# First phase of the kernel: regrouped input layernorm batches, moved vector-engine layernorm and weight preparation, and adjusted TensorE filler matmuls

A Trainium2 kernel in raw Bass, reviewed for correctness before it was run.

## The reference

~~~python
import numpy as np
import jax
import jax.numpy as jnp
def _softmax(x, axis=-1):
    return jax.nn.softmax(x, axis=axis)
def _gelu(x):
    return jax.nn.gelu(x, approximate=True)
def _silu(x):
    return jax.nn.silu(x)
def _sigmoid(x):
    return jax.nn.sigmoid(x)
def _layernorm(x, axis=-1, eps=1e-05):
    m = jnp.mean(x, axis=axis, keepdims=True)
    v = jnp.var(x, axis=axis, keepdims=True)
    return (x - m) / jnp.sqrt(v + eps)
def _scatter_add(tgt, idx, src, axis=0):
    return tgt.at[idx].add(src)
def _segment_sum(src, seg, n):
    return jax.ops.segment_sum(src, seg, n)
kernel_name = 'mk_adj_ffn_d2_adj_r2_33fd1d'
def setup_inputs(seed: int=0):
    np.random.seed(seed)
    _w = jnp.asarray
    def _rec_inputs():
        import jax
        import jax.numpy as jnp
        _gk = jax.random.key(seed)
        x = -0.0002928 + 1 * jax.random.normal(jax.random.fold_in(_gk, 1), (128, 64, 128), jnp.float32)
        _a = jax.random.bernoulli(jax.random.fold_in(_gk, 2), 0.125, (128, 64, 64))
        _a = jnp.logical_or(_a, jnp.swapaxes(_a, -1, -2))
        _a = jnp.logical_or(_a, jnp.eye(64, dtype=bool))
        _af = _a.astype(jnp.float32)
        _af = _af * jax.random.uniform(jax.random.fold_in(_gk, 3), (128, 64, 64), jnp.float32, 0.05, 1)
        adj = _af
        return (x, adj)
    x, adj = _rec_inputs()
    def _L0_gnn_setup():
        import jax, jax.numpy as jnp
        import numpy as np
        key = jax.random.key(seed)
        k1, k2, k3, k4 = jax.random.split(key, 4)
        B, N, F_in, F_out = (8, 1024, 128, 128)
        x = jax.random.normal(k1, (B, N, F_in), dtype=jnp.float32)
        adj = jax.random.uniform(k2, (B, N, N), dtype=jnp.float32)
        stdv = 1.0 / np.sqrt(F_out)
        weight = jax.random.uniform(k3, (F_in, F_out), dtype=jnp.float32, minval=-stdv, maxval=stdv)
        bias = jax.random.uniform(k4, (F_out,), dtype=jnp.float32, minval=-stdv, maxval=stdv)
        return {'x': x, 'adj': adj, 'weight': weight, 'bias': bias}
    _L0_gnn_all = _L0_gnn_setup()
    _L0_gnn_in = {k: v for k, v in _L0_gnn_all.items() if k in ('weight', 'bias')}
    del _L0_gnn_all
    def _L0_ffn_setup():
        import jax, jax.numpy as jnp
        import numpy as np
        B, T, C = (64, 192, 128)
        NH, NKV = (4, 2)
        HD = C // NH
        NREP = NH // NKV
        NE, TOPK = (8, 2)
        HID = int(8 / 3 * C)
        EPS_RMS = 1e-06
        def _rope_tables(t_len):
            inv_freq = 1.0 / 10000.0 ** (np.arange(0, HD, 2, dtype=np.float32) / HD)
            t = np.arange(t_len, dtype=np.float32)
            freqs = np.outer(t, inv_freq)
            emb = np.concatenate([freqs, freqs], axis=-1)
            return (jnp.asarray(np.cos(emb)), jnp.asarray(np.sin(emb)))
        def _rotate_half(x):
            h = x.shape[-1] // 2
            return jnp.concatenate([-x[..., h:], x[..., :h]], axis=-1)
        def _rmsnorm(v, w):
            return v * jax.lax.rsqrt(jnp.mean(v * v, axis=-1, keepdims=True) + EPS_RMS) * w
        key = jax.random.key(seed)
        ks = jax.random.split(key, 10)
        s = lambda k, shape: jax.random.normal(k, shape, jnp.float32) * 0.02
        return {'x': jax.random.normal(ks[0], (B, T, C), jnp.float32), 'ln1_w': jnp.ones((C,), jnp.float32), 'ln2_w': jnp.ones((C,), jnp.float32), 'wq': s(ks[1], (NH * HD, C)), 'wk': s(ks[2], (NKV * HD, C)), 'wv': s(ks[3], (NKV * HD, C)), 'wo': s(ks[4], (C, C)), 'router_w': s(ks[5], (NE, C)), 'w1': s(ks[6], (NE, HID, C)), 'w2': s(ks[7], (NE, C, HID)), 'w3': s(ks[8], (NE, HID, C))}
    _L0_ffn_all = _L0_ffn_setup()
    _L0_ffn_in = {k: v for k, v in _L0_ffn_all.items() if k in ('ln1_w', 'ln2_w', 'wq', 'wk', 'wv', 'wo', 'router_w', 'w1', 'w2', 'w3')}
    del _L0_ffn_all
    def _L1_gnn_setup():
        import jax, jax.numpy as jnp
        import numpy as np
        B, N, C_IN, C_OUT = (8, 1024, 128, 128)
        key = jax.random.key(seed)
        k1, k2, k3 = jax.random.split(key, 3)
        x = jax.random.normal(k1, (B, N, C_IN), dtype=jnp.float32)
        adj = jax.random.uniform(k2, (B, N, N), dtype=jnp.float32)
        limit = float(np.sqrt(6.0 / (C_IN + C_OUT)))
        weight = jax.random.uniform(k3, (C_IN, C_OUT), minval=-limit, maxval=limit, dtype=jnp.float32)
        bias = jnp.zeros((C_OUT,), dtype=jnp.float32)
        return {'x': x, 'adj': adj, 'weight': weight, 'bias': bias}
    _L1_gnn_all = _L1_gnn_setup()
    _L1_gnn_in = {k: v for k, v in _L1_gnn_all.items() if k in ('weight', 'bias')}
    del _L1_gnn_all
    def _L1_ffn_setup():
        import jax, jax.numpy as jnp
        import numpy as np
        E, D, H, TOP_K = (6, 128, 128, 2)
        ROUTER_H = D // 2
        key = jax.random.key(seed)
        ks = jax.random.split(key, 12)
        s = 1.0 / np.sqrt(D)
        sh = 1.0 / np.sqrt(H)
        sr = 1.0 / np.sqrt(ROUTER_H)
        return {'features': jax.random.normal(ks[0], (8, 2048, D), dtype=jnp.float32), 'router_w1': jax.random.uniform(ks[1], (D, ROUTER_H), jnp.float32, -s, s), 'router_b1': jnp.zeros((ROUTER_H,), jnp.float32), 'router_w2': jax.random.uniform(ks[2], (ROUTER_H, E), jnp.float32, -sr, sr), 'router_b2': jnp.zeros((E,), jnp.float32), 'expert_w1': jax.random.uniform(ks[3], (E, D, H), jnp.float32, -s, s), 'expert_b1': jnp.zeros((E, H), jnp.float32), 'expert_w2': jax.random.uniform(ks[4], (E, H, H), jnp.float32, -sh, sh), 'expert_b2': jnp.zeros((E, H), jnp.float32), 'expert_w3': jax.random.uniform(ks[5], (E, H, D), jnp.float32, -sh, sh), 'expert_b3': jnp.zeros((E, D), jnp.float32)}
    _L1_ffn_all = _L1_ffn_setup()
    _L1_ffn_in = {k: v for k, v in _L1_ffn_all.items() if k in ('router_w1', 'router_b1', 'router_w2', 'router_b2', 'expert_w1', 'expert_b1', 'expert_w2', 'expert_b2', 'expert_w3', 'expert_b3')}
    del _L1_ffn_all
    return {'x': x, 'adj': adj, 'L0_gnn_weight': _L0_gnn_in['weight'], 'L0_gnn_bias': _L0_gnn_in['bias'], 'L0_ffn_ln1_w': _L0_ffn_in['ln1_w'], 'L0_ffn_ln2_w': _L0_ffn_in['ln2_w'], 'L0_ffn_wq': _L0_ffn_in['wq'], 'L0_ffn_wk': _L0_ffn_in['wk'], 'L0_ffn_wv': _L0_ffn_in['wv'], 'L0_ffn_wo': _L0_ffn_in['wo'], 'L0_ffn_router_w': _L0_ffn_in['router_w'], 'L0_ffn_w1': _L0_ffn_in['w1'], 'L0_ffn_w2': _L0_ffn_in['w2'], 'L0_ffn_w3': _L0_ffn_in['w3'], 'L1_gnn_weight': _L1_gnn_in['weight'], 'L1_gnn_bias': _L1_gnn_in['bias'], 'L1_ffn_router_w1': _L1_ffn_in['router_w1'], 'L1_ffn_router_b1': _L1_ffn_in['router_b1'], 'L1_ffn_router_w2': _L1_ffn_in['router_w2'], 'L1_ffn_router_b2': _L1_ffn_in['router_b2'], 'L1_ffn_expert_w1': _L1_ffn_in['expert_w1'], 'L1_ffn_expert_b1': _L1_ffn_in['expert_b1'], 'L1_ffn_expert_w2': _L1_ffn_in['expert_w2'], 'L1_ffn_expert_b2': _L1_ffn_in['expert_b2'], 'L1_ffn_expert_w3': _L1_ffn_in['expert_w3'], 'L1_ffn_expert_b3': _L1_ffn_in['expert_b3']}
def reference(x, adj, L0_gnn_weight, L0_gnn_bias, L0_ffn_ln1_w, L0_ffn_ln2_w, L0_ffn_wq, L0_ffn_wk, L0_ffn_wv, L0_ffn_wo, L0_ffn_router_w, L0_ffn_w1, L0_ffn_w2, L0_ffn_w3, L1_gnn_weight, L1_gnn_bias, L1_ffn_router_w1, L1_ffn_router_b1, L1_ffn_router_w2, L1_ffn_router_b2, L1_ffn_expert_w1, L1_ffn_expert_b1, L1_ffn_expert_w2, L1_ffn_expert_b2, L1_ffn_expert_w3, L1_ffn_expert_b3):
    import jax
    import jax.numpy as jnp
    def _L0_gnn_ref(x, adj, weight, bias):
        import jax, jax.numpy as jnp
        import numpy as np
        support = jnp.einsum('bni,io->bno', x, weight)
        out = jnp.einsum('bnm,bmo->bno', adj, support)
        return out + bias
    def _L0_ffn_ref(x, ln1_w, ln2_w, wq, wk, wv, wo, router_w, w1, w2, w3):
        import jax, jax.numpy as jnp
        import numpy as np
        B, T, C = (64, 192, 128)
        NH, NKV = (4, 2)
        HD = C // NH
        NREP = NH // NKV
        NE, TOPK = (8, 2)
        HID = int(8 / 3 * C)
        EPS_RMS = 1e-06
        def _rope_tables(t_len):
            inv_freq = 1.0 / 10000.0 ** (np.arange(0, HD, 2, dtype=np.float32) / HD)
            t = np.arange(t_len, dtype=np.float32)
            freqs = np.outer(t, inv_freq)
            emb = np.concatenate([freqs, freqs], axis=-1)
            return (jnp.asarray(np.cos(emb)), jnp.asarray(np.sin(emb)))
        def _rotate_half(x):
            h = x.shape[-1] // 2
            return jnp.concatenate([-x[..., h:], x[..., :h]], axis=-1)
        def _rmsnorm(v, w):
            return v * jax.lax.rsqrt(jnp.mean(v * v, axis=-1, keepdims=True) + EPS_RMS) * w
        Bx, Tx, Cx = x.shape
        h = _rmsnorm(x, ln1_w)
        q = (h @ wq.T).reshape(Bx, Tx, NH, HD).transpose(0, 2, 1, 3)
        k = (h @ wk.T).reshape(Bx, Tx, NKV, HD).transpose(0, 2, 1, 3)
        v = (h @ wv.T).reshape(Bx, Tx, NKV, HD).transpose(0, 2, 1, 3)
        cos, sin = _rope_tables(Tx)
        cos, sin = (cos[None, None], sin[None, None])
        q = q * cos + _rotate_half(q) * sin
        k = k * cos + _rotate_half(k) * sin
        k = jnp.repeat(k, NREP, axis=1)
        v = jnp.repeat(v, NREP, axis=1)
        scores = jnp.einsum('bhtd,bhsd->bhts', q, k) / jnp.sqrt(jnp.float32(HD))
        causal = jnp.tril(jnp.ones((Tx, Tx), dtype=bool))
        scores = jnp.where(causal[None, None], scores, jnp.float32(-1e+30))
        att = jax.nn.softmax(scores, axis=-1)
        y = jnp.einsum('bhts,bhsd->bhtd', att, v).transpose(0, 2, 1, 3).reshape(Bx, Tx, Cx)
        x = x + y @ wo.T
        flat = _rmsnorm(x, ln2_w).reshape(-1, Cx)
        probs = jax.nn.softmax(flat @ router_w.T, axis=-1)
        tp, ti = jax.lax.top_k(probs, TOPK)
        tp = tp / (jnp.sum(tp, axis=-1, keepdims=True) + 1e-09)
        weights = jnp.sum(tp[..., None] * jax.nn.one_hot(ti, NE, dtype=flat.dtype), axis=1)
        out = jnp.zeros_like(flat)
        for e in range(NE):
            hh = jax.nn.silu(flat @ w1[e].T) * (flat @ w3[e].T)
            out = out + weights[:, e:e + 1] * (hh @ w2[e].T)
        return x + out.reshape(Bx, Tx, Cx)
    def _L1_gnn_ref(x, adj, weight, bias):
        import jax, jax.numpy as jnp
        import numpy as np
        B, N, C_IN, C_OUT = (8, 1024, 128, 128)
        d_inv_sqrt = (jnp.sum(adj, axis=-1) + 1e-05) ** (-0.5)
        adj_norm = d_inv_sqrt[..., :, None] * adj * d_inv_sqrt[..., None, :]
        support = jnp.einsum('bni,io->bno', x, weight)
        return jnp.einsum('bnm,bmo->bno', adj_norm, support) + bias
    def _L1_ffn_ref(features, router_w1, router_b1, router_w2, router_b2, expert_w1, expert_b1, expert_w2, expert_b2, expert_w3, expert_b3):
        import jax, jax.numpy as jnp
        import numpy as np
        E, D, H, TOP_K = (6, 128, 128, 2)
        ROUTER_H = D // 2
        rh = jax.nn.relu(features @ router_w1 + router_b1)
        expert_logits = jax.nn.softmax(rh @ router_w2 + router_b2, axis=-1)
        top_w, top_i = jax.lax.top_k(expert_logits, TOP_K)
        routing_weights = jax.nn.softmax(top_w, axis=-1)
        h1 = jax.nn.relu(jnp.einsum('bsd,edh->bseh', features, expert_w1) + expert_b1)
        h2 = jax.nn.relu(jnp.einsum('bseh,ehf->bsef', h1, expert_w2) + expert_b2)
        expert_out = jnp.einsum('bsef,efo->bseo', h2, expert_w3) + expert_b3
        sel = jnp.take_along_axis(expert_out, top_i[:, :, :, None], axis=2)
        combined = jnp.sum(sel * routing_weights[..., None], axis=2)
        return combined
    x = x + _L0_gnn_ref(_layernorm(x, axis=-1), adj, L0_gnn_weight, L0_gnn_bias)
    x = x + _L0_ffn_ref(_layernorm(x, axis=-1), L0_ffn_ln1_w, L0_ffn_ln2_w, L0_ffn_wq, L0_ffn_wk, L0_ffn_wv, L0_ffn_wo, L0_ffn_router_w, L0_ffn_w1, L0_ffn_w2, L0_ffn_w3)
    x = x + _L1_gnn_ref(_layernorm(x, axis=-1), adj, L1_gnn_weight, L1_gnn_bias)
    x = x + _L1_ffn_ref(_layernorm(x, axis=-1), L1_ffn_router_w1, L1_ffn_router_b1, L1_ffn_router_w2, L1_ffn_router_b2, L1_ffn_expert_w1, L1_ffn_expert_b1, L1_ffn_expert_w2, L1_ffn_expert_b2, L1_ffn_expert_w3, L1_ffn_expert_b3)
    return x
_drawn_inputs = setup_inputs
def setup_inputs(seed=0):
    import zlib
    import numpy as np
    out = dict(_drawn_inputs(seed))
    spreads = {'L0_ffn_ln1_w': (1.0, 0.6),
     'L0_ffn_ln2_w': (1.0, 0.6),
     'L1_gnn_bias': (0.0, 0.8),
     'L1_ffn_router_b1': (0.0, 0.426),
     'L1_ffn_router_b2': (0.0, 0.546),
     'L1_ffn_expert_b1': (0.0, 2.0),
     'L1_ffn_expert_b2': (0.0, 2.0),
     'L1_ffn_expert_b3': (0.0, 1.584)}
    factors = {'L0_ffn_wq': 8.0,
     'L0_ffn_wk': 8.0,
     'L0_ffn_wv': 5.906,
     'L0_ffn_wo': 5.829,
     'L0_ffn_router_w': 8.0,
     'L0_ffn_w1': 8.0,
     'L0_ffn_w2': 8.0,
     'L0_ffn_w3': 8.0,
     'L1_ffn_expert_w1': 3.129,
     'L1_ffn_expert_w2': 2.718}
    for name, (base, spread) in spreads.items():
        noise = np.random.default_rng([zlib.crc32(name.encode()), seed]).standard_normal(out[name].shape)
        drawn = base * np.exp(spread * noise) if base else spread * noise
        out[name] = jnp.asarray(drawn.astype(out[name].dtype))
    for name, factor in factors.items():
        out[name] = (out[name] * factor).astype(out[name].dtype)
    return out
~~~

## The kernel before

This version passed the check below.

Parts that the change does not touch are left out, as marked.

~~~python
from contextlib import ExitStack
import numpy as np
import concourse.bass as bass
from concourse import mybir
P = 128
NB, NN, C = 128, 64, 128
TOK = NB * NN
TG = 4
GT = TG * P
NG = TOK // GT
GR = GT // NN
NH, HD = 4, 32
NE0, HID = 8, 341
HIDP = HID + 1
KC = 3
NE1, RH = 6, 64
R = 2 * P
MB = TOK // R
REG = MB + 1
DUM = NE0 * REG
NBLK = (2 * TOK + NE0 * (R - 1)) // R
NDUM = NE0
ROWS = (DUM + NDUM) * R
C_ID, C_COS, C_SIN, C_MASK = 0, 128, 192, 256
C_TRI, C_ONE, C_IOTA, C_BASE = 320, 448, 576, 584
C_POS, C_JS, C_TRI8 = 593, 595, 595 + MB
LEAD, LOOPED = 16, 60
C_N = C_TRI8 + 64
def constants():
# ... lines 30 to 35 left out
    c[:, C_COS:C_COS + NN] = np.tile(np.cos(emb).T, (NH, 1))
    c[:, C_SIN:C_SIN + NN] = np.tile((np.sin(emb) * sign).T, (NH, 1))
# ... lines 38 to 58 left out
def build(nc, x, adj_t, gnn0_w, gnn0_b, ln1, ln2, wqkv, wo, router0, w13, w2, gnn1_w, gnn1_b,
# ... lines 60 to 62 left out
    ALU, ACT, AX = mybir.AluOpType, mybir.ActivationFunctionType, mybir.AxisListType
    V, S, T, G = nc.vector, nc.scalar, nc.tensor, nc.gpsimd
    SCALE = float(HD) ** -0.5
    slots_in = nc.dram_tensor("slots_in", (ROWS, C), f32, kind="Internal").ap()
    deg_dram = nc.dram_tensor("deg_dram", (TOK,), f32, kind="Internal").ap()
    slots_out = nc.dram_tensor("slots_out", (NBLK * R, C), f32, kind="Internal").ap()
    gates_dram = [nc.dram_tensor(f"gates_dram{i}", (NE1, GT), f32, kind="Internal").ap() for i in range(2)]
# ... lines 70 to 73 left out
    with ExitStack() as whole:
        def sb_in(ctx):
            return lambda name, shape, dt=f32: ctx.enter_context(nc.sbuf_tensor(name, shape, dt))
        def sem_in(ctx):
            return lambda name: ctx.enter_context(nc.semaphore(name))
        sb, sem = sb_in(whole), sem_in(whole)
        all_banks = whole.enter_context(nc.psum_tensor("banks", [P, 8 * 512], f32))
# ... lines 81 to 89 left out
        w2_sb = sb("w2_sb", [P, NE0 * KC * C])
        deg_all, deg_t, ld_deg = sb("deg_all", [P, NG * TG]), sb("deg_t", [NG * TG, P]), sem("ld_deg")
        table, due = sb("table", [1, 2, NBLK], i32), sb("due", [1, 8], i32)
        top_all = sb("top_all", [P, NG * TG, 8])
        flat = [sb(f"flat{i}", [P, TG, C]) for i in range(2)]
        zrow, slot_now0 = sb("zrow", [P, C]), [sb(f"slot_now{i}", [P, 2 * TG], u32) for i in range(2)]
        zero_fill, zero_fill2 = sem("zero_fill"), sem("zero_fill2")
        scattered = [sem(f"scattered{i}") for i in range(2)]
        fill = sb("fill", [1, 8], i32)
        slots_f, nblk = sb("slots_f", [P, NG, 2 * TG]), sb("nblk", [P, 8])
        rr2, deg_raw, deg_out, flat_last = sb("rr2", [P, NG * TG]), sb("deg_raw", [16, GT]), sem("deg_out"), sem("flat_last")
        REST14 = (4, 2, 5, 1, 7)
        with ExitStack() as ctx:
            sb, sem = sb_in(ctx), sem_in(ctx)
            gw, gb, wo_sb, wo_n = sb("gw", [P, C]), sb("gb", [P, C]), sb("wo_sb", [P, C + NE0]), sb("wo_n", [P, C])
            adjn, halves = sb("adjn", [P, NG * TG, NN]), sb("halves", [P, 23])
            one_raw, one2, gb2 = sb("one_raw", [NN, P]), sb("one2", [NN, P], f32r), sb("gb2", [NN, P], f32r)
            rw, wq = sb("rw", [P, NE0]), sb("wq", [P, 512 + NN + NE0])
            trib, oneb = sb("trib", [P, P], bf16), sb("oneb", [P, P], bf16)
            identb, maskb = sb("identb", [P, P], bf16), sb("maskb", [P, NN], bf16)
            xn, tT, yn, yT, junk = (sb(n, [P, TG, C]) for n in ("xn", "tT", "yn", "yT", "junk"))
            adjt = [sb(f"adjt{i}", [P, TG, C]) for i in range(2)]
            hp = [sb(f"hp{i}", [P, TG, C]) for i in range(4)]
            hT = sb("hT", [P, GT])
            qk_cos, qk_sin, qk_rot = (sb(n, [P, 2, GT]) for n in ("qk_cos", "qk_sin", "qk_rot"))
            v_diag = sb("v_diag", [P, GR, 2, 66])
            sc, pr = sb("sc", [P, TG, NH, NN]), sb("pr", [P, TG, NH, NN])
            prT = sb("prT", [P, 2, TG, P])
            mhalf = sb("mhalf", [P, NG * TG])
            st_a, mv_a = sb("st_a", [P, NG * TG, 6]), sb("mv_a", [P, NG * TG, 2])
            var_a, rs_a, nm_a = (sb(n, [P, NG * TG]) for n in ("var_a", "rs_a", "nm_a"))
            st_b, mv_b = sb("st_b", [P, NG * TG, 6]), sb("mv_b", [P, NG * TG, 2])
            var_b, rs_b = sb("var_b", [P, NG, 2, TG]), sb("rs_b", [P, NG, 2, TG])
            nmr, inv_h, ratio = (sb(n, [P, NG * TG]) for n in ("nmr", "inv_h", "ratio"))
            ss, ssv = (sb(n, [P, NG * TG]) for n in ("ss", "ssv"))
            mx, rden = sb("mx", [P, NH, TG]), sb("rden", [P, TG, NH])
            v_logits, lg, top, rank = ([sb(f"{n}{i}", [P, TG, 8]) for i in range(2)] for n in ("v_logits", "lg", "top", "rank"))
            topi, topf = [sb(f"topi{i}", [P, TG, 8], u32) for i in range(2)], [sb(f"topf{i}", [P, TG, 2]) for i in range(2)]
            oh, ohr = ([sb(f"{n}{i}", [P, TG, 2, 8]) for i in range(2)] for n in ("oh", "ohr"))
            sel_all = sb("sel_all", [P, NG + 1, TG + 1, 8], bf16)
            full, cnti = sb("full", [1, 8]), sb("cnti", [P, 8], i32)
            LN = ((0,), (1,), (2, 3), (4, 5, 6), (7, 8, 9), (10, 11, 12), (13, 14, 15))
            LN_AT = (0, 1, 2, 3, 5, 6, 7)
            ld_x = [sem(f"ld_x{b}") for b in range(len(LN))]
            ld_adj = [sem(f"ld_adj{i}") for i in range(2)]
            ld_w, ld_w2, ld_v, ld_cst, ld_adjn = (sem(n) for n in ("ld_w", "ld_w2", "ld_v", "ld_cst", "ld_adjn"))
            zeroed, dve_w, pool_w, dve_t, pe_t = (sem(n) for n in ("zeroed", "dve_w", "pool_w", "dve_t", "pe_t"))
            B_GNNT, B_GNN, B_HT, B_V = 3, 2, 2, 3
            B_PQ, B_PQS, B_PK, B_PKS = 4, 2, 5, 3
            B_SC, B_PRT, B_Y, B_YT = 4, (6, 7), (0, 1), 1
            B_WO, B_RANK, B_COUNT = (0, 1), 4, 5
            B_DEG = 2
            Q_AT = 0
            DEEP = 7
            def in_order(*lists):
                for names in lists:
                    steps = Steps(sem("at_" + names.split()[0]), names)
                    for n in steps.names:
                        at[n], step_of[n] = steps.sem, steps
            def upto(n, groups):
                return step_of[n].at(n, groups - 1)
            at, step_of = {}, {}
            in_order("ln_st ln_mv ln_var ln_nm", "mv1 var1 nmr inv ratio", "max sub", "lg top topi topf oh sel rk ohr", "slotf slot dtop", "qks qkc qkr vl", "x1 st1",
                     "pqs pks pq", *"ln_pow xn gnnT tT gnn rstd1 hp hT hTc pk v vd scores exp prT prTc y rden yn yT yTc wo f2 ssq ssv rms flat ssum rank deg".split())
            def sweep(body):
                for i in range(NG + DEEP):
                    body([i - k if 0 <= i - k < NG else None for k in range(DEEP + 1)], [b for b in range(len(LN)) if LN_AT[b] == i])
            def tiles(a, g):
                return a[:, g * TG:(g + 1) * TG]
            def two_banks(a, b, n):
                lo, hi = min(a, b), max(a, b)
                return all_banks[:, :].rearrange("p (b c) -> p b c", b=8)[:, lo:hi + 1:hi - lo, 0:n]
            wo_out = two_banks(B_WO[0], B_WO[1], 2 * (C + NE0)).rearrange("p j (t c) -> p j t c", t=2)
            y_out = two_banks(B_Y[0], B_Y[1], 2 * NH * 33).rearrange("p j (n e) -> p j n e", e=33)
            scored = all_banks[:, B_SC * 512:(B_SC + NH) * 512].rearrange("p (h c) -> p h c", h=NH)[:, :, 0:TG * NN].rearrange("p h (t s) -> p h t s", t=TG)
            with nc.Block() as block:
                @block.sync
                def _(sp):
                    def load_x(b):
                        for g in LN[b]:
                            sp.dma_start(base_all[:, g * TG:(g + 1) * TG, :], x[g * GT:(g + 1) * GT, :].rearrange("(t p) c -> p t c", p=P)).then_inc(ld_x[b], 16)
                    def load_adj(g):
                        if g < 2:
                            sp.wait_ge(zeroed, g + 1)
                        else:
                            sp.wait_ge(at["gnnT"], upto("gnnT", g - 1))
                        rows = adj_t[g * GT:(g + 1) * GT, :].rearrange("(t b m) n -> b m t n", b=2, m=NN)
                        for b in range(2):
                            sp.dma_start(adjt[g % 2][b * NN:(b + 1) * NN, :, b * NN:(b + 1) * NN], rows[b]).then_inc(ld_adj[g % 2], 16)
                    load_x(0)
                    sp.dma_start(cst[:, :], consts).then_inc(ld_cst, 16)
                    load_adj(0)
                    load_x(1)
                    for dst, src in ((wq[:, 0:512 + NN], wqkv), (rw[:, :], router0), (wo_sb[:, 0:C], wo)):
                        sp.dma_start(dst, src).then_inc(ld_w, 16)
                    load_adj(1)
                    load_x(2)
                    load_x(3)
                    load_adj(2)
                    sp.dma_start(w2_sb[:, :], w2).then_inc(ld_w2, 16)
                    sp.wait_ge(zeroed, 3)
                    for k in range(NDUM):
                        sp.dma_start(two_tiles((DUM + k) * R), zrow[:, :].unsqueeze(1).broadcast_to([P, 2, C])).then_inc(zero_fill, 16)
                    load_adj(3)
                    load_x(4)
                    for e in range(NE0):
                        sp.dma_start(two_tiles(e * REG * R), zrow[:, :].unsqueeze(1).broadcast_to([P, 2, C])).then_inc(zero_fill, 16)
                    load_x(5)
                    load_adj(4)
                    load_x(6)
                    for g in range(5, NG):
                        load_adj(g)
                        if g == 8:
                            sp.dma_start(adjn[:, :, :], adj_t.rearrange("(t p) n -> p t n", p=P)).then_inc(ld_adjn, 16)
                    for e in range(4):
                        sp.dma_start(w_raw[:, e, :], w13[:, e * 2 * HIDP:(e + 1) * 2 * HIDP]).then_inc(ld_wr[e], 16)
                    sp.wait_ge(ld_w2, 16)
                @block.gpsimd
                def _(pool):
                    for i in range(2):
                        G.memset(adjt[i][:, :, :], 0.0).then_inc(zeroed, 1)
                        if i == 0:
                            G.memset(mhalf[:, :], -0.5).then_inc(pool_w, 1)
                            G.memset(one_raw[:, :], 0.0).then_inc(pool_w, 1)
                            G.memset(halves[:, :], 0.0).then_inc(pool_w, 1)
                    G.memset(zrow[:, :], 0.0).then_inc(zeroed, 1)
                    pool.wait_ge(pool_w, 3)
                    pool.wait_ge(zeroed, 3)
                    G.memset(one_raw[0:1, :], 1.0).then_inc(pool_w, 1)
                    pool.wait_ge(pool_w, 4)
                    G.memset(halves[0:NN, 7:8], 1.0).then_inc(pool_w, 1)
                    pool.wait_ge(pool_w, 5)
                    G.memset(one_raw[NN // 2:NN // 2 + 1, :], 1.0).then_inc(pool_w, 1)
                    pool.wait_ge(pool_w, 6)
                    G.memset(halves[NN:P, 15:16], 1.0).then_inc(pool_w, 1)
                    pool.wait_ge(pool_w, 7)
                    G.memset(sel_all[:, 0, TG, :], 0.0).then_inc(pool_w, 1)
                    G.memset(v_diag[:, :, :, :], 0.0).then_inc(pool_w, 1)
                    pool.wait_ge(pool_w, 9)
                    G.memset(v_diag[0:NN, :, :, 32:33], 1.0).then_inc(pool_w, 1)
                    pool.wait_ge(pool_w, 10)
                    G.memset(v_diag[NN:P, :, :, 65:66], 1.0).then_inc(pool_w, 1)
                    pool.wait_ge(pool_w, 11)
                    def ln_pow(bs):
                        for b in bs:
                            pool.wait_ge(at["ln_var"], upto("ln_var", b + 1))
                            s = slice(LN[b][0] * TG, (LN[b][-1] + 1) * TG)
                            G.tensor_tensor(rs_a[:, s], var_a[:, s], mhalf[:, s], ALU.pow).then_inc(at["ln_pow"], 1)
                    def rstd1(g):
                        if g is not None:
                            pool.wait_ge(at["var1"], upto("var1", g + 1))
# ... lines 241 to 245 left out
                    def scatter(n, g):
                        if g is not None and g < NG - 1 and not (g == NG - 2 and n in REST14):
# ... lines 248 to 252 left out
                            G.indirect_dma_start(
                                out=slots_in, out_offset=bass.IndirectOffsetOnAxis(ap=slot_now0[g % 2][:, n:n + 1], axis=0),
                                in_=flat[g % 2][:, n // 2, :], in_offset=None, bounds_check=ROWS - 1).then_inc(scattered[g % 2], 16)
                    def body(g, new):
                        ln_pow(new)
                        scatter(2, g[6])
                        scatter(5, g[6])
# ... lines 260 to 269 left out
                def _(act):
# ... lines 271 to 273 left out
                    def xn_(g):
                        if g is not None:
                            act.wait_ge(at["ln_nm"], upto("ln_nm", [b for b in range(len(LN)) if g in LN[b]][0] + 1))
                            if exists(g - 1):
                                act.wait_ge(at["gnnT"], upto("gnnT", g))
# ... lines 279 to 348 left out
                            for t in range(TG):
                                n = g * TG + t
                                last = S.activation(flat[g % 2][:, t, :], f2_all[:, n, :], ACT.Copy, scale=rr2[:, n:n + 1])
                            last.then_inc(at["flat"], 1)
                    def degc():
                        act.wait_ge(at["deg"], upto("deg", 1))
                        S.activation(deg_raw[:, :], banks[B_DEG][0:16, :], ACT.Copy)
                    def body(g, new):
                        hTc(g[5])
                        tT_(g[3])
                        exp(g[6])
                        hp_(g[4])
                        ssq(g[7])
                        if g[7] == NG - 1:
                            degc()
                        prTc(g[6])
                        xn_(g[2])
                        flat_(g[7])
                        vd(g[5])
                        yTc(g[6])
                    sweep(body)
                    act.wait_ge(dve_w, 13)
                    S.activation(top_all[:, :, :], top_all[:, :, :], ACT.Exp)
                @block.vector
                def _(dve):
                    def bias_rows():
                        dve.wait_ge(ld_v, 16 * 4)
                        dve.wait_ge(pool_w, 7)
                        V.tensor_copy(one2[:, :], one_raw[:, :]).then_inc(dve_w, 1)
                        V.tensor_copy(gb2[:, :], gb[0:NN, :]).then_inc(dve_w, 1)
                        dve.wait_ge(dve_w, 2)
                        V.tensor_tensor(gb2[NN // 2:, :], gb[NN // 2:NN, :], gb2[NN // 2:, :].bitcast(f32), ALU.subtract).then_inc(dve_w, 1)
                    def weights():
                        dve.wait_ge(ld_w, 16 * 3)
                        dve.wait_ge(ld_cst, 16)
                        V.tensor_scalar(wq[:, 512 + NN:], rw[:, :], ln[:, 1:2], None, ALU.mult).then_inc(dve_w, 1)
                        V.tensor_scalar(wq[:, 0:512 + NN], wq[:, 0:512 + NN], ln[:, 0:1], None, ALU.mult).then_inc(dve_w, 1)
                        V.tensor_copy(trib[:, :], cst[:, C_TRI:C_TRI + P]).then_inc(dve_w, 1)
                        V.tensor_copy(oneb[:, :], cst[:, C_ONE:C_ONE + P]).then_inc(dve_w, 1)
                        V.tensor_copy(identb[:, :], cst[:, C_ID:C_ID + P]).then_inc(dve_w, 1)
                        V.tensor_copy(maskb[:, :], cst[:, C_MASK:C_MASK + NN]).then_inc(dve_w, 1)
                        dve.wait_ge(pe_t, 1)
                        V.tensor_copy(wo_n[:, :], banks[5][:, 0:P]).then_inc(dve_w, 1)
                    def router_rows():
                        dve.wait_ge(pe_t, 2)
                        V.tensor_copy(wo_sb[:, C:C + NE0], banks[5][:, P:P + NE0]).then_inc(dve_w, 1)
                    def ln_st(bs):
                        for b in bs:
                            dve.wait_ge(ld_x[b], 16 * len(LN[b]))
                            s = range(LN[b][0] * TG, (LN[b][-1] + 1) * TG)
                            for n in s:
                                last = V.bn_stats(st_a[:, n, :], base_all[:, n, :])
                            last.then_inc(at["ln_st"], 1)
                            dve.wait_ge(at["ln_st"], upto("ln_st", b + 1))
                            for n in s:
                                last = V.bn_aggr(mv_a[:, n, :], st_a[:, n, :])
                            last.then_inc(at["ln_mv"], 1)
                            dve.wait_ge(at["ln_mv"], upto("ln_mv", b + 1))
                            V.tensor_scalar(var_a[:, s.start:s.stop], mv_a[:, s.start:s.stop, 1], 1e-5, None, ALU.add).then_inc(at["ln_var"], 1)
                    def ln_nm(bs):
                        for b in bs:
                            dve.wait_ge(at["ln_pow"], upto("ln_pow", b + 1))
                            s = slice(LN[b][0] * TG, (LN[b][-1] + 1) * TG)
                            V.scalar_tensor_tensor(nm_a[:, s], mv_a[:, s, 0], -1.0, rs_a[:, s], ALU.mult, ALU.mult).then_inc(at["ln_nm"], 1)
                    def x1_(g):
                        if g is not None:
                            dve.wait_ge(at["gnn"], upto("gnn", g + 1))
                            V.tensor_tensor(tiles(base_all, g), banks[B_GNN][:, :].rearrange("p (t c) -> p t c", t=TG), tiles(base_all, g), ALU.add).then_inc(at["x1"], 1)
                    def st1(g):
                        if g is not None:
                            dve.wait_ge(at["x1"], upto("x1", g + 1))
                            for n in range(g * TG, (g + 1) * TG):
                                last = V.bn_stats(st_b[:, n, :], base_all[:, n, :])
                            last.then_inc(at["st1"], 1)
                    def mv1(g):
                        if g is not None:
                            dve.wait_ge(at["st1"], upto("st1", g + 1))
                            for n in range(g * TG, (g + 1) * TG):
                                last = V.bn_aggr(mv_b[:, n, :], st_b[:, n, :])
                            last.then_inc(at["mv1"], 1)
                    def var1(g):
                        if g is not None:
                            dve.wait_ge(at["mv1"], upto("mv1", g + 1))
# ... lines 432 to 538 left out
                                dve.wait_ge(pool_w, 8)
                            else:
                                dve.wait_ge(at["ssum"], upto("ssum", g))
                            dve.wait_ge(at["sel"], upto("sel", g + 1))
                            with nc.allow_low_precision("counts of at most NG * TG are exact in bf16"):
                                V.reduce_sum(sel_all[:, g + 1, TG, :], sel_all[:, g, :, :].rearrange("p t e -> p e t"), AX.X).then_inc(at["ssum"], 1)
                    def dtop_(g):
                        if g is not None:
                            dve.wait_ge(at["top"], upto("top", g + 1))
                            V.tensor_tensor(tiles(top_all, g), top[g % 2][:, :, :], top[g % 2][:, :, 0:1].broadcast_to([P, TG, 8]), ALU.subtract).then_inc(at["dtop"], 1)
                    def rk(g):
                        if g is not None:
                            dve.wait_ge(at["rank"], upto("rank", g + 1))
                            V.tensor_tensor(rank[g % 2][:, :, :], banks[B_RANK][:, 0:TG * 8].rearrange("p (t e) -> p t e", t=TG),
                                            cst[:, C_BASE:C_BASE + 8].unsqueeze(1).broadcast_to([P, TG, 8]), ALU.add).then_inc(at["rk"], 1)
                    def ohr_(g):
                        if g is not None:
                            dve.wait_ge(at["rk"], upto("rk", g + 1))
                            V.tensor_tensor(ohr[g % 2][:, :, :, :], oh[g % 2][:, :, :, :], rank[g % 2][:, :, :].unsqueeze(2).broadcast_to([P, TG, 2, 8]), ALU.mult).then_inc(at["ohr"], 1)
                    def slotf(g):
                        if g is not None:
                            dve.wait_ge(at["ohr"], upto("ohr", g + 1))
                            V.reduce_sum(slots_f[:, g, :], ohr[g % 2][:, :, :, :].rearrange("p t k e -> p (t k) e"), AX.X).then_inc(at["slotf"], 1)
                    def slot(g):
                        if g is not None:
                            dve.wait_ge(at["slotf"], upto("slotf", g + 1))
                            if exists(g - 2):
                                dve.wait_ge(scattered[g % 2], 16 * 2 * TG * (g // 2))
                            V.tensor_copy(slot_now0[g % 2][:, :], slots_f[:, g, :]).then_inc(at["slot"], 1)
                    def scale_top(g0, g1):
                        dve.wait_ge(at["dtop"], upto("dtop", g1))
                        dve.wait_ge(at["rms"], upto("rms", g1))
                        s = slice(g0 * TG, g1 * TG)
                        V.tensor_tensor(top_all[:, s, :], top_all[:, s, :], rr2[:, s].unsqueeze(2).broadcast_to([P, (g1 - g0) * TG, 8]), ALU.mult).then_inc(dve_w, 1)
                    def body(g, new):
                        slotf(g[6])
                        mv1(g[2])
                        slot(g[6])
                        yn_(g[5])
                        var1(g[2])
                        max_(g[4])
                        ln_st(new)
                        sub(g[4])
                        dtop_(g[6])
                        lg_(g[5])
                        nmr_(g[2])
                        if g[6] != NG - 1:
                            ssum(g[6])
                        top_(g[5])
                        f2_(g[5])
                        topi_(g[5])
                        qks(g[3])
                        topf_(g[5])
                        qkc(g[3])
                        oh_(g[5])
                        ln_nm(new)
                        ssv_(g[5])
                        sel_(g[5])
                        if g[5] == NG - 1:
                            ssum(g[5])
                        qkr(g[3])
                        vl(g[3])
                        x1_(g[1])
                        rk(g[5])
                        ratio_(g[2])
                        st1(g[1])
                        ohr_(g[5])
                        rden_(g[4])
                        if g[0] == 0:
                            bias_rows()
                        if g[1] == 0:
                            weights()
                        if g[2] == 0:
                            router_rows()
                        if g[6] == NG - 4:
                            scale_top(0, NG - 4)
                    sweep(body)
                    n = [0]
                    def link(ins):
                        n[0] += 1
                        ins.then_inc(dve_t, 1)
                        dve.wait_ge(dve_t, n[0])
                    dve.wait_ge(pe_t, 3)
                    link(V.tensor_scalar(full[:, :], banks[B_COUNT][0:1, 8:16], float(R), -16.0 * 2 * TG, ALU.is_ge, ALU.mult))
                    link(V.tensor_scalar(due[:, :], full[:, :], 16.0 * TG * NG, None, ALU.add))
                    link(V.scalar_tensor_tensor(fill[:, :], banks[B_COUNT][0:1, 0:8], float(R), cst[0:1, C_BASE:C_BASE + 8], ALU.max, ALU.add))
                    link(V.tensor_scalar(cnti[:, :], banks[B_COUNT][:, 0:8], 1.0, float(R - 1), ALU.max, ALU.add))
                    link(V.tensor_scalar(cnti[:, :], cnti[:, :], 8, None, ALU.arith_shift_right))
                    link(V.tensor_copy(nblk[:, :], cnti[:, :]))
                    link(V.tensor_copy(table[:, 0, 0:8], cst[0:1, C_IOTA:C_IOTA + 8]))
                    scale_top(NG - 4, NG)
                @block.tensor
                def _(pe):
                    def gnnT(g):
                        if g is not None:
                            if exists(g - 3):
                                pe.wait_ge(at["vd"], upto("vd", g - 2))
                                pe.wait_ge(at["vl"], upto("vl", g - 2))
                            elif exists(g - 1):
                                pe.wait_ge(at["tT"], upto("tT", g))
                            pe.wait_ge(ld_adj[g % 2], (g // 2 + 1) * 32)
                            pe.wait_ge(at["xn"], upto("xn", g + 1))
                            for t in range(TG):
                                last = T.matmul(banks[B_GNNT][:, t * P:(t + 1) * P], xn[:, t, :], adjt[g % 2][:, t, :], start=True, stop=True)
                            last.then_inc(at["gnnT"], 1)
                    def gnn(g):
                        if g is not None:
                            if exists(g - 2):
                                pe.wait_ge(at["qks"], upto("qks", g - 1))
                            elif exists(g - 1):
                                pe.wait_ge(at["x1"], upto("x1", g))
                            if g == 0:
                                pe.wait_ge(ld_v, 16 * 4)
# ... lines 652 to 767 left out
                    def rank_(g):
                        if g is not None:
# ... lines 770 to 778 left out
                                pe.wait_ge(at["ssum"], upto("ssum", g))
                            pe.wait_ge(at["sel"], upto("sel", g + 1))
                            bank = banks[B_RANK]
                            T.matmul(bank[:, 0:TG * 8], trib[:, :], sel_all[:, g, 0:TG, :].rearrange("p t e -> p (t e)"), start=True, stop=False)
                            T.matmul(bank[:, 0:TG * 8], oneb[:, :], sel_all[:, g, TG:TG + 1, :].broadcast_to([P, TG, 8]), start=False, stop=False)
                            for t in range(TG - 1):
                                last = T.matmul(bank[:, (t + 1) * 8:TG * 8], oneb[:, :],
                                                sel_all[:, g, t:t + 1, :].broadcast_to([P, TG - 1 - t, 8]), start=False, stop=t == TG - 2)
                            last.then_inc(at["rank"], 1)
                    def opening(n, bank=B_SC):
                        for k in range(n):
                            T.matmul(banks[bank][:, 0:P], zrow[:, :], zrow[:, :], start=True, stop=True)
                    def router_of_wo(step):
                        if step == 0:
                            pe.wait_ge(ld_w, 16 * 3)
                            T.transpose(banks[5][:, 0:P], wo_sb[:, 0:C], ident).then_inc(pe_t, 1)
                        else:
                            pe.wait_ge(dve_w, 10)
                            T.matmul(banks[5][:, P:P + NE0], wo_n[:, :], wq[:, 512 + NN:], start=True, stop=True).then_inc(pe_t, 1)
                    def deg_(j0, j1):
                        if j0 == 0:
                            pe.wait_ge(at["qks"], upto("qks", NG))
                            pe.wait_ge(ld_adjn, 16)
                        for j in range(j0, j1):
                            last = T.matmul(banks[B_DEG][0:16, :], halves[:, 7 - j:23 - j], adjn[:, 8 * j:8 * j + 8, :].rearrange("p t n -> p (t n)"), start=j == 0, stop=j == 7)
                        if j1 == 8:
                            last.then_inc(at["deg"], 1)
                    def body(g, new):
                        if g[3] == 0:
                            router_of_wo(1)
                        pk(g[4])
                        prT_(g[5])
                        if g[5] == NG - 1:
                            deg_(1, 3)
                        v(g[4])
                        gnn(g[2])
                        rank_(g[6])
                        y(g[5])
                        if g[5] == NG - 1:
                            deg_(3, 5)
                        scores(g[4])
                        hT_(g[3])
                        yT_(g[5])
                        if g[4] == NG - 1:
                            deg_(0, 1)
                        gnnT(g[1])
                        wo_(g[5])
                        if g[5] == NG - 1:
                            deg_(5, 8)
                        pqs(g[3])
                        pks(g[3])
                        pq(g[3])
                        if g[1] is not None and g[1] < 2:
                            opening(10)
                        if g[1] == 0:
                            router_of_wo(0)
                    pe.wait_ge(zeroed, 3)
                    opening(14)
                    pe.wait_ge(ld_cst, 16)
                    sweep(body)
                    pe.wait_ge(at["sub"], upto("sub", NG))
                    pe.wait_ge(at["ssum"], upto("ssum", NG))
                    T.matmul(banks[B_COUNT][:, 8:16], oneb[:, :], sel_all[:, NG - 2, TG, :], start=True, stop=True)
                    T.matmul(banks[B_COUNT][:, 0:8], oneb[:, :], sel_all[:, NG, TG, :], start=True, stop=True).then_inc(pe_t, 1)
                    opening(6, B_PRT[0])
        with ExitStack() as ctx:
            sb, sem = sb_in(ctx), sem_in(ctx)
            xs, ys = sb("xs", [P, 4, 2, C]), sb("ys", [P, 2, 2, C])
            widths = (P, P, HIDP - 2 * P)
            xT_hi, xT_lo = sb("xT_hi", [P, 2, R], f32r), sb("xT_lo", [P, 2, R], f32r)
            w_hi, w_lo = sb("w_hi", [P, 2, 2 * HIDP], f32r), sb("w_lo", [P, 2, 2 * HIDP], f32r)
            w_hi_done, w_lo_done = sem("w_hi_done"), sem("w_lo_done")
            act1, prod = sb("act1", [P, 2, KC, R]), sb("prod", [P, 2, KC, R])
            ld = [sem(f"ld_slots{u}") for u in range(4)]
            st = [sem(f"st_slots{j}") for j in range(2)]
            padded, real, gated, based = sem("padded"), sem("real_slots"), sem("gated"), sem("based")
            xT_done, first_done, rest_done, h_done, y_done = (sem(n) for n in ("pe_xT", "pe_first", "pe_rest", "pe_h", "pe_y"))
            hi_done, silu_done, silu_rest = sem("hi_done"), sem("silu_done"), sem("silu_rest")
            lo_done, prod_done, y_copied = sem("lo_done"), sem("prod_done"), sem("y_copied")
            gw, gb = sb("gw1", [P, C]), sb("gb1", [P, C])
            rw1, rw1_hi, rw1_lo = sb("rw1", [P, P]), sb("rw1_hi", [P, P], f32r), sb("rw1_lo", [P, P], f32r)
            rb1, rw2, rb2 = sb("rb1", [P, 1]), sb("rw2", [P, 8]), sb("rb2", [P, 8])
            ew1_hi, ew1_lo = sb("ew1_hi", [P, NE1 * C], f32r), sb("ew1_lo", [P, NE1 * C], f32r)
            ew2, ew3 = sb("ew2", [P, NE1 * C]), sb("ew3", [P, NE1 * C])
            eb1, eb2 = sb("eb1", [P, NE1]), sb("eb2", [P, NE1])
            eb3, eb3_hi, eb3_s = sb("eb3", [P, C]), sb("eb3_hi", [P, C], f32r), sb("eb3_s", [P, C], f32r)
            mhalf = sb("mhalf1", [P, NG * TG])
            adjt = [sb(f"adjt_c{i}", [P, TG, C]) for i in range(2)]
            rows = [sb(f"expert_rows{i}", [P, 2 * TG, C]) for i in range(2)]
            slot_now = [sb(f"slot_c{i}", [P, 2 * TG], u32) for i in range(2)]
            gate_now = [sb(f"gate_c{i}", [P, 2 * TG]) for i in range(2)]
            deg = [sb(f"deg{i}", [P, TG]) for i in range(2)]
            f3_hi = [sb(f"f3_hi{i}", [P, GT], f32r) for i in range(2)]
            f3_lo = [sb(f"f3_lo{i}", [P, GT], f32r) for i in range(2)]
            gate_bc = [f2_all[:, i * NE1 * TG:(i + 1) * NE1 * TG, :].rearrange("p (n t) c -> p n (t c)", n=NE1) for i in range(2)]
# ... lines 874 to 884 left out
            AHEAD = LOOPED + 5
            DEG_BLOCK, degrees = 8, sem("degrees")
            PREPARED = 8 + TG - 1
# ... lines 888 to 908 left out
            NW = 17
            B_AT, B_GNN, B_F3T, B_RH, B_LOGITS, B_GATET = 2, 6, 5, 2, (7, 2), 0
            B_A, B_B = (5, 7, 5, 3, 4, 7), (5, 0, 1, 6, 0, 3)
            B_C, B_OT = 1, 3
            FIRST_F3 = "rh"
            FIRST_M, LAST_M = 0, "m5"
            DEEP = 6
            EVEN = DEEP + DEEP % 2
# ... lines 917 to 969 left out
            with nc.Block() as block:
# ... lines 971 to 1058 left out
                def _(pool):
                    def last_groups():
# ... lines 1061 to 1065 left out
                        for n in range(2 * TG):
# ... lines 1067 to 1071 left out
                            elif n == 5:
                                G.memset(gate[:, :, :], 0.0).then_inc(zeroed, 1)
                    def weights():
                        G.memset(mhalf[:, :], -0.5).then_inc(padded, 1)
                        G.memset(rb2[:, :], -1e30).then_inc(zeroed, 1)
# ... lines 1077 to 1164 left out
                    last_groups()
                    weights()
                    sweep(pool, body)
                @block.scalar
# ... lines 1169 to 1290 left out
                def _(dve):
# ... lines 1292 to 1376 left out
                    NS = NG * 2 * TG
# ... lines 1378 to 1974 left out
def kernel(**inputs):
# ... lines 1976 to 1979 left out
    args = {k[3:]: nc.dram_tensor(k, v.shape, mybir.dt.float32, kind="ExternalInput").ap() for k, v in arrays.items()}
    out = nc.dram_tensor("out_0", (TOK, C), mybir.dt.float32, kind="ExternalOutput").ap()
# ... lines 1982 to 1985 left out
~~~

## The change

The change shortens the pipeline's start. It splits the input layernorm into eight batches so that early groups wait for less data, and it computes the statistics of the batch for groups 3 and 4 at the end of step 2, where the vector engine has slack. `ln_nm` moves to the end of the step once the pipeline is running, so the vector engine does not wait for GpSimd's power in the middle of a step. The weight scaling moves ahead of the group-0 work, and the filler matmuls are spread differently to keep TensorE warm.

~~~diff
--- before.py
+++ after.py
@@ -127,10 +127,11 @@
             topi, topf = [sb(f"topi{i}", [P, TG, 8], u32) for i in range(2)], [sb(f"topf{i}", [P, TG, 2]) for i in range(2)]
             oh, ohr = ([sb(f"{n}{i}", [P, TG, 2, 8]) for i in range(2)] for n in ("oh", "ohr"))
             sel_all = sb("sel_all", [P, NG + 1, TG + 1, 8], bf16)
             full, cnti = sb("full", [1, 8]), sb("cnti", [P, 8], i32)
-            LN = ((0,), (1,), (2, 3), (4, 5, 6), (7, 8, 9), (10, 11, 12), (13, 14, 15))
-            LN_AT = (0, 1, 2, 3, 5, 6, 7)
+            LN = ((0,), (1,), (2,), (3, 4), (5,), (6, 7, 8), (9, 10, 11), (12, 13, 14, 15))
+            LN_AT = (0, 1, 2, 3, 3, 5, 6, 7)
+            LN_LATE, LN_FROM = 3, 2
             ld_x = [sem(f"ld_x{b}") for b in range(len(LN))]
             ld_adj = [sem(f"ld_adj{i}") for i in range(2)]
             ld_w, ld_w2, ld_v, ld_cst, ld_adjn = (sem(n) for n in ("ld_w", "ld_w2", "ld_v", "ld_cst", "ld_adjn"))
             zeroed, dve_w, pool_w, dve_t, pe_t = (sem(n) for n in ("zeroed", "dve_w", "pool_w", "dve_t", "pe_t"))
@@ -184,20 +185,21 @@
                         sp.dma_start(dst, src).then_inc(ld_w, 16)
                     load_adj(1)
                     load_x(2)
                     load_x(3)
+                    load_x(4)
                     load_adj(2)
                     sp.dma_start(w2_sb[:, :], w2).then_inc(ld_w2, 16)
                     sp.wait_ge(zeroed, 3)
                     for k in range(NDUM):
                         sp.dma_start(two_tiles((DUM + k) * R), zrow[:, :].unsqueeze(1).broadcast_to([P, 2, C])).then_inc(zero_fill, 16)
                     load_adj(3)
-                    load_x(4)
+                    load_x(5)
                     for e in range(NE0):
                         sp.dma_start(two_tiles(e * REG * R), zrow[:, :].unsqueeze(1).broadcast_to([P, 2, C])).then_inc(zero_fill, 16)
-                    load_x(5)
+                    load_x(6)
                     load_adj(4)
-                    load_x(6)
+                    load_x(7)
                     for g in range(5, NG):
                         load_adj(g)
                         if g == 8:
                             sp.dma_start(adjn[:, :, :], adj_t.rearrange("(t p) n -> p t n", p=P)).then_inc(ld_adjn, 16)
@@ -386,8 +388,9 @@
                         V.tensor_copy(trib[:, :], cst[:, C_TRI:C_TRI + P]).then_inc(dve_w, 1)
                         V.tensor_copy(oneb[:, :], cst[:, C_ONE:C_ONE + P]).then_inc(dve_w, 1)
                         V.tensor_copy(identb[:, :], cst[:, C_ID:C_ID + P]).then_inc(dve_w, 1)
                         V.tensor_copy(maskb[:, :], cst[:, C_MASK:C_MASK + NN]).then_inc(dve_w, 1)
+                    def wo_rows():
                         dve.wait_ge(pe_t, 1)
                         V.tensor_copy(wo_n[:, :], banks[5][:, 0:P]).then_inc(dve_w, 1)
                     def router_rows():
                         dve.wait_ge(pe_t, 2)
@@ -576,9 +579,11 @@
                         slot(g[6])
                         yn_(g[5])
                         var1(g[2])
                         max_(g[4])
-                        ln_st(new)
+                        ln_st([b for b in new if b != LN_LATE])
+                        if g[1] == 0:
+                            weights()
                         sub(g[4])
                         dtop_(g[6])
                         lg_(g[5])
                         nmr_(g[2])
@@ -590,9 +595,10 @@
                         qks(g[3])
                         topf_(g[5])
                         qkc(g[3])
                         oh_(g[5])
-                        ln_nm(new)
+                        if g[2] is None:
+                            ln_nm(new)
                         ssv_(g[5])
                         sel_(g[5])
                         if g[5] == NG - 1:
                             ssum(g[5])
@@ -603,12 +609,16 @@
                         ratio_(g[2])
                         st1(g[1])
                         ohr_(g[5])
                         rden_(g[4])
+                        if g[0] == LN_FROM:
+                            ln_st([LN_LATE])
+                        if g[2] is not None:
+                            ln_nm(new)
                         if g[0] == 0:
                             bias_rows()
                         if g[1] == 0:
-                            weights()
+                            wo_rows()
                         if g[2] == 0:
                             router_rows()
                         if g[6] == NG - 4:
                             scale_top(0, NG - 4)
@@ -816,8 +826,10 @@
                         y(g[5])
                         if g[5] == NG - 1:
                             deg_(3, 5)
                         scores(g[4])
+                        if g[3] == 0:
+                            opening(5)
                         hT_(g[3])
                         yT_(g[5])
                         if g[4] == NG - 1:
                             deg_(0, 1)
@@ -828,9 +840,9 @@
                         pqs(g[3])
                         pks(g[3])
                         pq(g[3])
                         if g[1] is not None and g[1] < 2:
-                            opening(10)
+                            opening(3)
                         if g[1] == 0:
                             router_of_wo(0)
                     pe.wait_ge(zeroed, 3)
                     opening(14)
~~~

## The check

The check is the build for the chip, then a run in the instruction-level simulator with its race detector on. The run must end, and the outputs must be finite and agree with the reference within bounds. The ways it can end:

A. it passes
B. a data race: two accesses to the same memory (SBUF, PSUM or DRAM) that nothing orders, a PSUM bank conflict among them
C. a semaphore race: a wait that different increments can meet, or an increment or clear that is not ordered with a wait and can change what the wait sees
D. deadlock or hang: instructions wait on each other for ever, whether the build finds the cycle, the simulator stops, or the run times out
E. NaN or inf turns up in an output or on the way
F. wrong values: finite, but they differ from the reference by more than the check allows
G. a read of memory that was never written or still holds another tile's data, or an access out of bounds
H. the build refuses the kernel: no space, an operand or instruction that the hardware rules do not allow, or a check of the builder such as low-precision accumulation
I. the chip stops the program with an error

## The review, before the run

**Layernorm step semaphore (least trusted).** `in_order("ln_st ln_mv ln_var ln_nm", ...)` builds one `Steps` with a single semaphore for all four names. `at[n]` is that semaphore, and `upto(n, groups)` depends only on the name and the batch. `Steps` itself is not shown. With every step adding 1, the threshold can only be 4·b + position + 1. The other lists fit this: "lg top topi topf oh sel rk ohr", "slotf slot dtop" and "qks qkc qkr vl" are each issued in exactly list order for one group per step. The scheme therefore requires st, mv, var, nm of batch b to finish before st of batch b+1.

The old body kept that order with `ln_st(new)` followed by `ln_nm(new)`. Tracing the new VectorE stream:

- i=0: batch 0 gives 1, 2, 3, and the early `ln_nm` gives 4.
- i=1: batch 1 gives 5 to 8.
- i=2: `ln_st([b for b in new if b != LN_LATE])` handles batch 2 and gives 9, 10, 11. Here `g[2]` is 0, so the early `ln_nm` is skipped.
- End of i=2: `if g[0] == LN_FROM: ln_st([LN_LATE])` comes before `if g[2] is not None: ln_nm(new)`. The `bn_stats` of batch 3 raise the count to 12.
- Next, `dve.wait_ge(at["ln_st"], upto("ln_st", b + 1))` with b=3 needs 3·4+1 = 13.

The only missing increment is nm of batch 2, which lies later in the same VectorE stream. No other engine increments this semaphore, so VectorE waits on itself for ever.

Step 3 repeats the fault: `ln_st([4])` runs before nm of batch 3.

**Side effect on ScalarE.** `xn_(2)` waits for `upto("ln_nm", 3)` = 12, which the `bn_stats` of batch 3 now supply. It can run before `nm_a[:, 8:12]` is written and read NaN-filled memory. GpSimd's `rs_a` for that batch also loses its ordering through `ln_nm`. A checker that stops at the first such read could report that before the stall. Otherwise the NaN stays inside a run that cannot finish.

**Can VectorE reach that point?** `x1_(1)` needs `gnn(1)`. TensorE's `router_of_wo(1)` ahead of it needs `dve_w` of 10, and bias (3), weights (6) and `wo_rows` (1) supply that at i=1. ScalarE's `tT_(1)` comes before `xn_(2)`. `load_x(3)` is queued behind waits on `zeroed` only. VectorE therefore gets there.

**`dve_w`.** The order is 3, 9, 10, then `router_rows` 11 and `scale_top` 12 and 13, matching `act.wait_ge(dve_w, 13)`. Safe.

**`weights()` moved earlier.** Its loads, `ld_w` and `ld_cst`, depend on no VectorE work. `bias_rows` at i=0 has already waited for `ld_v`. `wo_rows` keeps its old place and its `pe_t` wait. Safe.

**Loads.** All eight batches are loaded, and `ld_x[b]` is waited at `16 * len(LN[b])`. Every group from 0 to 15 appears once. `load_x(5)` and `load_x(6)` sit behind `load_adj(3)`, and `load_x(7)` also behind `load_adj(4)`; these `gnnT` waits are met well before the batches are due. Safe.

**Late `ln_nm` by itself.** nm of batch 2 at the end of i=2 is needed by `xn_(2)`, which follows `tT_(1)` on ScalarE. `x1_(1)` does not need it. The later placement alone makes no cycle; putting the batch 3 statistics ahead of it does.

**Filler matmuls.** `opening(5)` writes bank 4 at i=3, before `pqs`, `pks` and `pq` of group 0 and after `scores(None)`. The router columns sit in bank 5. `zrow` is covered by `zeroed` of 3. Safe.

**Shapes and numerics.** Slices follow `LN[b]` and the arithmetic is unchanged. Nothing new here.

Chances: A 4%, B 5%, C 3%, D 76%, E 5%, F 1%, G 5%, H 1%, I 0%.

Forecast: D

## The result

The version failed with a data race.

~~~text
RaceCondition: Single-core race (core 0)
READ(rs_a) without proper synchronization with prior op WRITE(rs_a) which is Pool instruction #23, but this READ is only synchronized with Pool instructions through #22.
Prior Instruction I-176 :  PL TensorTensor wait:S[at_ln_st]>=11 out=[dt.float32@rs_a_set+8:[[64, 128], [1, 4]]] in=[dt.float32@var_a_set+8:[[64, 128], [1, 4]], dt.float32@mhalf_set+8:[[64, 128], [1, 4]]] op=AluOpType.pow  update:S[at_ln_pow]++1
Current Instruction I-655 : ACT Activation wait:S[at_gnnT]>=2 out=[dt.float32@xn_set:[[512, 128], [1, 128]]] in=[dt.float32@base_all_set+1024:[[8192, 128], [1, 128]], dt.float32@nm_a_set+8:[[64, 128], [1, 1]], dt.float32@rs_a_set+8:[[64, 128], [1, 1]], 0] func=ActivationFunctionType.Identity 
~~~

## The repair

A later version passed the same check. Against the failing version:

~~~diff
--- before.py
+++ after.py
@@ -144,19 +144,19 @@
             DEEP = 7
             def in_order(*lists):
                 for names in lists:
                     steps = Steps(sem("at_" + names.split()[0]), names)
                     for n in steps.names:
                         at[n], step_of[n] = steps.sem, steps
             def upto(n, groups):
                 return step_of[n].at(n, groups - 1)
             at, step_of = {}, {}
-            in_order("ln_st ln_mv ln_var ln_nm", "mv1 var1 nmr inv ratio", "max sub", "lg top topi topf oh sel rk ohr", "slotf slot dtop", "qks qkc qkr vl", "x1 st1",
+            in_order("ln_st ln_mv ln_var", "ln_nm", "mv1 var1 nmr inv ratio", "max sub", "lg top topi topf oh sel rk ohr", "slotf slot dtop", "qks qkc qkr vl", "x1 st1",
                      "pqs pks pq", *"ln_pow xn gnnT tT gnn rstd1 hp hT hTc pk v vd scores exp prT prTc y rden yn yT yTc wo f2 ssq ssv rms flat ssum rank deg".split())
             def sweep(body):
                 for i in range(NG + DEEP):
                     body([i - k if 0 <= i - k < NG else None for k in range(DEEP + 1)], [b for b in range(len(LN)) if LN_AT[b] == i])
             def tiles(a, g):
                 return a[:, g * TG:(g + 1) * TG]
             def two_banks(a, b, n):
                 lo, hi = min(a, b), max(a, b)
                 return all_banks[:, :].rearrange("p (b c) -> p b c", b=8)[:, lo:hi + 1:hi - lo, 0:n]
@@ -604,22 +604,22 @@
                             ssum(g[5])
                         qkr(g[3])
                         vl(g[3])
                         x1_(g[1])
                         rk(g[5])
                         ratio_(g[2])
                         st1(g[1])
                         ohr_(g[5])
                         rden_(g[4])
+                        if g[2] is not None:
+                            ln_nm(new)
                         if g[0] == LN_FROM:
                             ln_st([LN_LATE])
-                        if g[2] is not None:
-                            ln_nm(new)
                         if g[0] == 0:
                             bias_rows()
                         if g[1] == 0:
                             wo_rows()
                         if g[2] == 0:
                             router_rows()
                         if g[6] == NG - 4:
                             scale_top(0, NG - 4)
                     sweep(body)
~~~

## Which parts matter

Each of these was run through the same check:

- only the part of the repair at lines 153 to 153 (from `in_order("ln_st ln_mv ln_var ln_nm", "mv1 var1 nmr inv ratio", "max su`) of the failing version: passed the check
- only the part of the repair at lines 613 to 616 (from `if g[0] == LN_FROM:`) of the failing version: deadlocked ("DeadlockException: Deadlock detected! / simulate(): machine quiescent with 21 timeline(s) still parked — deadlock: /   core 0 I-106: parked on SemWait { wait: SyncWait { sync_type: semaphore, id: 141, ant_name: Some("at_gnnT"), wait_mode: sem_ge_imm, wait_value: Some(4), wait_reg: None }, receive_overhead_ns: 0 }")

## Why

**The fault.** Four kinds of step share one semaphore: `in_order("ln_st ln_mv ln_var ln_nm", ...)`. Each batch adds four, so a threshold is 4·b plus the position in the list. The message confirms this: the GpSimd power waits for `S[at_ln_st]>=11`, which is 4·2+3, `ln_var` of batch 2. The thresholds mean what their names say only if the increments arrive in that order. The change breaks the order.

At step 2 the vector engine runs `ln_st([b for b in new if b != LN_LATE])` for batch 2 and reaches 9, 10, 11. The early `ln_nm` is skipped, because `g[2]` is 0. At the end of the step, `ln_st([LN_LATE])` stands before `if g[2] is not None: ln_nm(new)`. The `bn_stats` of batch 3 therefore raise the count to 12, which was meant to say that `ln_nm` of batch 2 is done.

**How the message comes about.** `xn_(2)` on ScalarE waits for `upto("ln_nm", 3)`, which is 12, and then for `at_gnnT` of 2. The reported instruction is its first tile: `base_all_set+1024` is tile 8, and `nm_a_set+8` and `rs_a_set+8` are column 8.

In the sound order, 12 comes from `nm_a`. The vector engine writes `nm_a` only after `dve.wait_ge(at["ln_pow"], upto("ln_pow", b + 1))`, so the wait also covers the GpSimd write of `rs_a`. The `bn_stats` of batch 3 follow no wait on that power. ScalarE thus passes its wait with nothing ordering it after Pool instruction #23, and the detector reports the read of `rs_a`. `nm_a` is exposed in the same way: its write for batch 2 comes later in the vector stream.

**The stall behind it.** After that increment the vector engine waits for 13 with the count at 12. The holder, `ln_nm` of batch 2, is later in the same vector stream, so the engine waits for itself. This run ended before that could be reported. The simulator's deadlock message speaks of a "machine quiescent"; ScalarE still had work it was allowed to start, and that work was the racing read.

**The repair.** The line `"ln_st ln_mv ln_var", "ln_nm"` gives `ln_nm` its own semaphore. `xn_(2)` then waits for 3 on a counter that only `ln_nm` raises. Batch 3's statistics go to 10 on the other counter and wait for 10. This line alone passed, with the late statistics still ahead of `ln_nm`. It restores the edge from the power through `nm_a` to the reader, so it is a cure and not a silencing.

The swap of `ln_nm(new)` and `ln_st([LN_LATE])` is neither needed nor enough. Alone, it makes batch 2's `ln_nm` supply 12, and batch 3 reaches 15. At the top of step 3, `ln_st([4])` raises the count to 16 and waits for 17, while `ln_nm` of batch 3 comes at the end of that step. That run deadlocked. Its wait for `at_gnnT` of 4 fits `load_adj(5)`; `xn_(4)` waits for the same value, but I-106 lies far below I-655, the first tile of `xn_(2)` in the failing run, which speaks against it. The load depends on `gnnT(3)`, which needs `xn_(3)`.

In that run 16 would also admit `xn_(3)` too early, yet no race was reported. The likely reason is that ScalarE runs `hp_(1)` first, and `nmr_(1)` comes after the stuck `ln_st` in the vector stream. The body of `hp_` is left out, so this is not settled.

The load regrouping, `weights()`, `wo_rows()` and the `opening` counts stayed in the passing version unchanged and have no part in the fault.

## On a chip

It would do harm, as the code's arithmetic shows, though nothing was run on a chip: ScalarE may read `rs_a` before GpSimd writes it and reads `nm_a` with no write before it, so `xn` gets wrong data. The vector engine then waits for 13 with only 12 increments possible, an unsatisfiable semaphore wait of the kind that the Trainium skill's "Debugging Trainium Hangs" gives as a cause of hangs.

## The review in hindsight

The review found the cause, with the right lines and numbers, and chose another letter. It even described the reported event: "GpSimd's `rs_a` for that batch also loses its ordering through `ln_nm`". The deciding step was counting 9, 10, 11 and then 12 from the wrong producer.

The error was in what comes first. The heading "Side effect on ScalarE" and the words "Otherwise the NaN stays inside a run that cannot finish" rank the early read below the stall, without following ScalarE to its end. The simulator's deadlock message names a quiescent machine, so it comes when no engine can go on. ScalarE could go on: its threshold of 12 was met and `gnnT(1)` does not need the stuck vector step. The review had itself placed `tT_(1)` before `xn_(2)` and shown that the vector engine gets past `x1_(1)`, which needs `tT_(1)`. What was left on ScalarE was `hp_(0)`, and the `nmr_(0)` and `ratio_(0)` steps stand before the late `ln_st`.

With the race detector stated in the check, that made a race the first report. The review gave it 5%.

## What to carry to other kernels

When several kinds of step share one counting semaphore, moving one of them past another changes what the thresholds from there on mean. Recount the increments in the new order, including a batch whose first steps now overtake the last step of the batch before. An increment that arrives early can do two things: let another engine through a wait without the data, and leave its own engine one short. To predict the first report, follow every engine that can still move, because this simulator's stall message reports a machine in which all have stopped; and prefer a semaphore per independent order to a swap that fixes one trip, since here the swap alone still deadlocked.
